# A change to a kernel

A Trainium2 kernel in Tile for eight cores. Each change is traced through the code before it is run; then its result is given, and at the end why.

## The inputs

From the reference program:

~~~python
kernel_name = 'mk_perceiver_d1_seqx_r2_32679e'
~~~

The reference program's inputs, by name, type and shape, before any split over the cores:

~~~text
x: bfloat16 [8, 128, 512]
ctx_1024: bfloat16 [8, 2048, 512]
L0_xattn_wq: bfloat16 [512, 512]
L0_xattn_bq: bfloat16 [512]
L0_xattn_wk: bfloat16 [512, 512]
L0_xattn_bk: bfloat16 [512]
L0_xattn_wv: bfloat16 [512, 512]
L0_xattn_bv: bfloat16 [512]
L0_xattn_wo: bfloat16 [512, 512]
L0_xattn_bo: bfloat16 [512]
L0_attn_Wq: bfloat16 [1024, 512]
L0_attn_Wk: bfloat16 [1024, 512]
L0_attn_Wv: bfloat16 [1024, 512]
L0_attn_Wo: bfloat16 [512, 1024]
L0_attn_lq1: bfloat16 [16, 32]
L0_attn_lk1: bfloat16 [16, 32]
L0_attn_lq2: bfloat16 [16, 32]
L0_attn_lk2: bfloat16 [16, 32]
L0_attn_rms_scale: bfloat16 [64]
L0_ffn_gate_w: bfloat16 [512, 8]
L0_ffn_gate_b: bfloat16 [8]
L0_ffn_expert_w: bfloat16 [8, 512, 512]
L0_ffn_expert_b: bfloat16 [8, 512]
~~~

## The kernel

This version passes the check below.

~~~python
from concourse import mybir
import concourse.bass as bass
from concourse.masks import make_identity
FP = mybir.dt.float32
BF = mybir.dt.bfloat16
AF = mybir.ActivationFunctionType
ALU = mybir.AluOpType
AX = mybir.AxisListType
ET = mybir.EngineType
CORES = ("core_a", "core_b", "hbm")
def input_shard_spec():
    return {"x": (CORES, None, None), "ctx_1024": (CORES, None, None)}
def kernel(tc, ins, outs):
    nc = tc.nc
    with tc.tile_pool(name="sb", bufs=1) as sb, tc.tile_pool(name="rot", bufs=2) as rot, \
            tc.tile_pool(name="ps", bufs=1, space=bass.MemoryType.PSUM) as ps:
        with tc.manual_schedule(engines={ET.PE, ET.DVE, ET.Activation, ET.Pool}):
            fin = compute(tc, nc, ins, sb, rot, ps)
        every = sb.tile([128, 2, 8, 256], BF, name="every", tag="PT2")
        with tc.collective(replica_groups=[list(range(8))], shared_outs=[every[:]], sems=2) as cc:
            for i in range(2):
                cc.remote_dma_broadcast_einops(every[:, i], fin[i][:], remote_sem=cc.sems[i], repeat="R p f -> S p R f")
            for i in range(2):
                cc.wait_inc(cc.sems[i], 16, acquire=[every[:, i]])
                nc.sync.dma_start(out=outs[0][:, :, i * 256:(i + 1) * 256].rearrange("r p f -> p r f"), in_=every[:, i])
def compute(tc, nc, ins, sb, rot, ps):
    x_d = ins["x"][0]
    ctx_d = ins["ctx_1024"][0]
    D, NCH = 512, 4
    SC = 32.0 ** -0.5
    V_, A_, G_, mm = nc.vector, nc.scalar, nc.gpsimd, nc.tensor.matmul
    def wtile(shape=(128, 512), dt=FP):
        return ps.tile(list(shape), dt, name="w", tag="w", bufs=2)
    def stile(shape=(128, 512), dt=FP):
        return ps.tile(list(shape), dt, name="s", tag="s", bufs=5)
    def otile(shape=(128, 512), dt=FP):
        return ps.tile(list(shape), dt, name="o", tag="o", bufs=1)
    def hslice(i):
        return slice(i * 256, (i + 1) * 256)
    def load_T(name, src, pieces=1):
        rows, cols = src.shape
        t = sb.tile([128, cols // 128, rows], BF, name=name, tag=name)
        r = rows // pieces
        for i in range(pieces):
            nc.sync.dma_start_transpose(out=t[:, :, i * r:(i + 1) * r], in_=src[i * r:(i + 1) * r, :])
        return t
    zz = sb.tile([128, 512], BF, name="zz")
    V_.memset(zz[:], 0.0)
    x_sb = sb.tile([128, D], BF, name="x_sb")
    A_.dma_start(out=x_sb[:], in_=x_d)
    A_.preload_act_table_set("natural_log_exp_and_others")
    bqk = sb.tile([128, 2, 4], BF, name="bqk")
    wk_d = ins["L0_xattn_wk"]
    wkT = sb.tile([128, 4, 512], BF, name="wkT")
    nc.sync.dma_start_transpose(out=wkT[:, :, 0:256], in_=wk_d[0:256, :])
    cT = [load_T("cT0", ctx_d[0:512, :])]
    with nc.allow_non_contiguous_dma(reason="small bias"):
        nc.sync.dma_start(out=bqk[:, 1], in_=ins["L0_xattn_bk"].rearrange("(m p) -> p m", p=128))
        nc.sync.dma_start_transpose(out=wkT[:, :, 256:512], in_=wk_d[256:512, :])
        wvT = load_T("wvT", ins["L0_xattn_wv"][:, :])
        wqT = load_T("wqT", ins["L0_xattn_wq"][:, :])
        nc.sync.dma_start(out=bqk[:, 0], in_=ins["L0_xattn_bq"].rearrange("(m p) -> p m", p=128))
    for c in range(1, NCH):
        cT.append(load_T(f"cT{c}", ctx_d[c * 512:(c + 1) * 512, :]))
    woT = load_T("woT", ins["L0_xattn_wo"][:, :])
    aqT = load_T("aqT", ins["L0_attn_Wq"][:, :])
    akT = load_T("akT", ins["L0_attn_Wk"][:, :])
    avT = load_T("avT", ins["L0_attn_Wv"][:, :])
    aoT = load_T("aoT", ins["L0_attn_Wo"][:, :])
    ident = sb.tile([128, 128], BF, name="ident")
    make_identity(nc, ident[:])
    V = [sb.tile([128, 16, 33], BF, name=f"V{i}") for i in range(16)]
    for i in range(16):
        G_.memset(V[i][:, :, 32:33], 1.0)
    maskn = sb.tile([128, 4, 128], BF, name="maskn")
    G_.memset(maskn[:], 0.0)
    G_.affine_select(out=maskn[:], in_=maskn[:], pattern=[[0, 4], [1, 128]], compare_op=ALU.is_ge,
                     fill=-30000.0, base=0, channel_multiplier=-1)
    maskf = maskn[:].rearrange("p a b -> p (a b)")
    bo_r = sb.tile([1, D], BF, name="bo_r")
    G_.dma_start(out=bo_r[:], in_=ins["L0_xattn_bo"].rearrange("(o d) -> o d", o=1))
    bv_bc = sb.tile([128, D], BF, name="bv_bc")
    G_.dma_start(out=bv_bc[:], in_=ins["L0_xattn_bv"].rearrange("(o d) -> o d", o=1).broadcast_to([128, D]))
    lq = []
    for n in ("lq1", "lk1", "lq2", "lk2"):
        t = sb.tile([1, 16, 32], BF, name=n)
        G_.dma_start(out=t[:], in_=ins["L0_attn_" + n].rearrange("(o h) d -> o h d", o=1))
        lq.append(t)
    identn = sb.tile([128, 128], BF, name="identn")
    G_.tensor_scalar(identn[:], ident[:], -1.0, None, op0=ALU.mult)
    gb_r = sb.tile([1, 8], BF, name="gb_r")
    G_.dma_start(out=gb_r[:], in_=ins["L0_ffn_gate_b"].rearrange("(o d) -> o d", o=1))
    gw = sb.tile([128, 4, 8], BF, name="gw")
    G_.dma_start(out=gw[:], in_=ins["L0_ffn_gate_w"].rearrange("(k p) e -> p k e", p=128))
    eb = sb.tile([8, D], BF, name="eb")
    G_.dma_start(out=eb[:], in_=ins["L0_ffn_expert_b"][:, :])
    rs = sb.tile([128, 1], BF, name="rs")
    for i in range(2):
        G_.dma_start(out=rs[i * 64:(i + 1) * 64], in_=ins["L0_attn_rms_scale"].rearrange("(p o) -> p o", o=1))
    pr = []
    for a, b in ((0, 1), (2, 3)):
        t = rot.tile([1, 16, 32], FP, name="pr", tag="t2")
        G_.tensor_tensor(out=t[:], in0=lq[a][:], in1=lq[b][:], op=ALU.mult)
        pr.append(t)
    eps = sb.tile([128, 1], FP, name="eps")
    V_.memset(eps[:], 1e-5)
    ones1 = sb.tile([1, 128], FP, name="ones1")
    V_.memset(ones1[:], 1.0)
    ones1b = sb.tile([1, 128], BF, name="ones1b")
    V_.memset(ones1b[:], 1.0)
    onec = sb.tile([128, 1], BF, name="onec")
    V_.memset(onec[:], 1.0)
    def warm(s, n):
        for _ in range(n):
            mm(s[:], lhsT=zz[:, 0:128], rhs=zz[:], start=True, stop=False, skip_group_check=True)
    def fill_mask(s):
        mm(s[:], lhsT=ident[:], rhs=maskf, start=True, stop=False, skip_group_check=True)
    def ln_stats(parts, name):
        st = sb.tile([128, len(parts), 6], FP, name=name + "st")
        mv = sb.tile([128, 2], FP, name=name + "mv")
        rstd = sb.tile([128, 1], FP, name=name + "rs")
        for i, p in enumerate(parts):
            V_.bn_stats(out=st[:, i], in_=p)
        V_.bn_aggr(out=mv[:], in_=st[:])
        A_.activation(rstd[:], mv[:, 1:2], AF.Ln, bias=eps[:], scale=1.0)
        A_.activation(rstd[:], rstd[:], AF.Exp, scale=-0.5)
        return mv, rstd
    def ln_apply_T(parts, mv, rstd, name):
        h = sb.tile([128, 512], BF, name=name + "h", tag="lnh")
        hT = sb.tile([128, 4, 128], BF, name=name + "hT", tag="lnhT")
        xc = sb.tile([128, 256], FP, name=name + "xc", tag="lnxc")
        nmr = sb.tile([128, 1], FP, name=name + "nmr")
        V_.tensor_scalar(xc[:], parts[0], mv[:, 0:1], None, op0=ALU.subtract)
        V_.scalar_tensor_tensor(out=nmr[:], in0=mv[:, 0:1], scalar=-1.0, in1=rstd[:], op0=ALU.mult, op1=ALU.mult)
        V_.tensor_scalar(h[:, hslice(0)], xc[:], rstd[:], None, op0=ALU.mult)
        A_.activation(h[:, hslice(1)], parts[1], AF.Identity, bias=nmr[:], scale=rstd[:])
        for i in range(2):
            p = (otile, stile)[i]((128, 2, 128), BF)
            for k in range(2):
                kk = i * 2 + k
                nc.tensor.transpose(p[:, k], h[:, kk * 128:(kk + 1) * 128], ident[:])
            V_.tensor_copy(hT[:, 2 * i:2 * i + 2], p[:])
        return hT
    warm(stile(), 9)
    qT = sb.tile([128, 4, 128], BF, name="qT")
    KT = [[sb.tile([128, 512], BF, name=f"KT{c}_{m}") for m in range(4)] for c in range(NCH)]
    PTc = [sb.tile([128, 16, 4, 128], BF, name=f"PT{c}", tag=f"PT{c}") for c in range(NCH)]
    bqkf = sb.tile([128, 2, 4], FP, name="bqkf")
    def K_mm(g):
        c, m = divmod(g, 4)
        kp = stile() if g < 2 else wtile()
        for k in range(4):
            mm(kp[:], lhsT=wkT[:, k, m * 128:(m + 1) * 128], rhs=cT[c][:, k], start=(k == 0), stop=(k == 3))
        return kp
    def K_unit(g, kp=None):
        c, m = divmod(g, 4)
        kp = kp or K_mm(g)
        if g < 4:
            A_.activation(KT[c][m][:], kp[:], AF.Identity, bias=bqkf[:, 1, m:m + 1])
        else:
            V_.tensor_scalar(KT[c][m][:], kp[:], bqkf[:, 1, m:m + 1], None, op0=ALU.add)
    def V_unit(kt):
        c, t = divmod(kt, 4)
        vp = wtile()
        for k in range(4):
            mm(vp[:], lhsT=cT[c][:, k, t * 128:(t + 1) * 128], rhs=wvT[:, k], start=(k == 0), stop=(k == 3))
        V_.tensor_tensor(out=V[kt][:, :, 0:32], in0=vp[:].rearrange("p (h d) -> p h d", d=32),
                         in1=bv_bc[:].rearrange("p (h d) -> p h d", d=32), op=ALU.add)
    def S_batch(g):
        c, m = divmod(g, 4)
        s = [stile() for _ in range(4)]
        for t in range(4):
            for j in range(4):
                r = slice(32 * j, 32 * j + 32)
                mm(s[j][:, t * 128:(t + 1) * 128], lhsT=KT[c][m][r, t * 128:(t + 1) * 128],
                   rhs=qT[r, m], start=True, stop=True)
        for j in range(4):
            A_.activation(PTc[c][:, m * 4 + j], s[j][:].rearrange("p (a b) -> p a b", b=128), AF.Exp, scale=SC)
    O = [None, None]
    okf = sb.tile([128, 64], BF, name="okf")
    okv = sb.tile([128, 64], FP, name="okv")
    okc = sb.tile([128, 64], FP, name="okc")
    rl = okv[:, 0:16].unsqueeze(2)
    def clamp(a, b):
        G_.tensor_scalar(okc[:, a:b], okv[:, a:b], 2.0 ** -60, 2.0 ** 60, op0=ALU.max, op1=ALU.min)
    def PV_unit(kt, g=0, heads=range(8)):
        c, t = divmod(kt, 4)
        if O[g] is None:
            O[g] = (otile, stile)[g]()
        for hh in heads:
            h = g * 8 + hh
            mm(O[g][:, hh * 33:(hh + 1) * 33], lhsT=PTc[c][:, h, t], rhs=V[kt][:, h],
               start=(kt == 0 and hh == 0), stop=(kt == 15), skip_group_check=True)
    mv, rstd = ln_stats([x_sb[:]], "ln1")
    kp01 = [K_mm(0), K_mm(1)]
    h1T = ln_apply_T([x_sb[:, hslice(0)], x_sb[:, hslice(1)]], mv, rstd, "ln1")
    V_.tensor_copy(bqkf[:, 1], bqk[:, 1])
    K_unit(0, kp01[0])
    K_unit(1, kp01[1])
    K_unit(2)
    K_unit(3)
    V_unit(0)
    V_.tensor_copy(bqkf[:, 0], bqk[:, 0])
    qp = stile((128, 4, 128))
    for m in range(4):
        for k in range(4):
            mm(qp[:, m], lhsT=wqT[:, k, m * 128:(m + 1) * 128], rhs=h1T[:, k], start=(k == 0), stop=(k == 3))
    V_.tensor_tensor(out=qT[:], in0=qp[:], in1=bqkf[:, 0].unsqueeze(2).broadcast_to([128, 4, 128]), op=ALU.add)
    V_unit(1)
    plan = ["V2 V3", "K4 V4", "K5 V5", "K6 V6", "K7 V7", "K8 V8", "K9 P0 P1 P2", "K10 V9", "K11 V10", "K12 V11",
            "K13 P3 P4 P5", "K14 V12", "K15 V13", "V14 P6 P7 P8", "V15 P9 P10 P11", ""]
    for g in range(16):
        S_batch(g)
        for u in plan[g].split():
            {"K": K_unit, "V": V_unit, "P": PV_unit}[u[0]](int(u[1:]))
        if g == 6:
            sm = [sb.tile([1, 16], FP, name=f"sm{i}") for i in range(2)]
            ex = [sb.tile([1, 16], FP, name=f"ex{i}") for i in range(2)]
            V_.reduce_sum(out=sm[0][:], in_=pr[0][:], axis=AX.X)
        if g == 7:
            V_.reduce_sum(out=sm[1][:], in_=pr[1][:], axis=AX.X)
        if g == 9:
            for i in range(2):
                A_.activation(ex[i][:], sm[i][:], AF.Exp)
        if g == 10:
            rsf = sb.tile([128, 1], FP, name="rsf")
            V_.tensor_scalar(rsf[:], rs[:], 1.0 - 0.8, None, op0=ALU.mult)
            lam1 = sb.tile([1, 2, 16], FP, name="lam1")
            V_.scalar_tensor_tensor(out=lam1[:, 0], in0=ex[0][:], scalar=0.8, in1=ex[1][:], op0=ALU.add, op1=ALU.subtract)
            V_.scalar_tensor_tensor(out=lam1[:, 1], in0=lam1[:, 0], scalar=-1.0, in1=lam1[:, 0], op0=ALU.mult, op1=ALU.max)
            V_.tensor_scalar(lam1[:, 1], lam1[:, 1], 1.0, None, op0=ALU.add)
            V_.reciprocal(lam1[:, 1], lam1[:, 1])
    ewt = [sb.tile([128, 4, 4, 512], BF, name=f"ew{i}", tag=f"PT{i}") for i in range(2)]
    ew = [ewt[e // 4][:, e % 4] for e in range(8)]
    for e in range(8):
        nc.sync.dma_start(out=ew[e], in_=ins["L0_ffn_expert_w"][e].rearrange("(k p) d -> p k d", p=128))
    co = sb.tile([128, 16, 32], BF, name="co")
    cof = co[:].rearrange("p h d -> p (h d)")
    coT = sb.tile([128, 4, 128], BF, name="coT")
    xw = [wtile((128, 256)) for _ in range(2)]
    def resid(i):
        mm(xw[i][:], lhsT=ident[:], rhs=x_sb[:, hslice(i)], start=True, stop=False, skip_group_check=True)
        mm(xw[i][:], lhsT=ones1b[:], rhs=bo_r[:, hslice(i)], start=False, stop=False, skip_group_check=True)
    def norm(g):
        og = O[g][:, 0:264].rearrange("p (h d) -> p h d", d=33)
        hs = slice(g * 8, g * 8 + 8)
        V_.reciprocal(rl[:, hs], og[:, :, 32:33])
        V_.tensor_tensor(out=co[:, hs], in0=og[:, :, 0:32], in1=rl[:, hs].broadcast_to([128, 8, 32]), op=ALU.mult)
    def tr(g):
        p = otile((128, 2, 128), BF)
        for k in range(2):
            kk = g * 2 + k
            nc.tensor.transpose(p[:, k], cof[:, kk * 128:(kk + 1) * 128], ident[:])
        V_.tensor_copy(coT[:, 2 * g:2 * g + 2], p[:])
    def wo(hg, i):
        mm(xw[i][:], lhsT=coT[:, hg], rhs=woT[:, hg, hslice(i)], start=False, stop=(hg == 3), skip_group_check=True)
    for kt in range(8):
        PV_unit(kt, 1)
    for kt in range(12, 16):
        PV_unit(kt, 0)
    norm(0)
    for kt in range(8, 12):
        PV_unit(kt, 1)
    for kt in range(12, 16):
        PV_unit(kt, 1, range(4))
    tr(0)
    for kt in range(12, 16):
        PV_unit(kt, 1, range(4, 8))
    norm(1)
    clamp(0, 16)
    resid(0)
    resid(1)
    lam2 = sb.tile([128, 2, 16], FP, name="lam2")
    lps = stile((128, 2, 16))
    mm(lps[:], lhsT=ones1[:], rhs=lam1[:], start=True, stop=True)
    A_.activation(lam2[:], lps[:], AF.Copy)
    lam, la = lam2[:, 0], lam2[:, 1]
    tr(1)
    S2 = [stile() for _ in range(4)]
    for i in range(2):
        wo(0, i)
        wo(1, i)
    for i in range(2):
        wo(2, i)
        wo(3, i)
    xwa = [p[:] for p in xw]
    mv, rstd = ln_stats(xwa, "ln2")
    for j in (0, 1, 2, 3, 0, 1, 2, 3):
        fill_mask(S2[j])
    h2T = ln_apply_T(xwa, mv, rstd, "ln2")
    x1h = sb.tile([128, D], BF, name="x1h")
    x1l = sb.tile([128, D], BF, name="x1l")
    for i in range(2):
        A_.activation(x1h[:, hslice(i)], xw[i][:], AF.Copy)
        V_.tensor_tensor(out=x1l[:, hslice(i)], in0=xw[i][:], in1=x1h[:, hslice(i)], op=ALU.subtract)
    aq = sb.tile([128, 8, 128], BF, name="aq")
    ak = sb.tile([128, 8, 128], BF, name="ak")
    V2 = sb.tile([128, 1024], BF, name="V2")
    P2 = sb.tile([128, 8, 4, 128], BF, name="P2", tag="PT3")
    def qk_unit(half, dst, w, pt, eng):
        p = pt((128, 4, 128))
        for kh in range(2):
            for mi in range(4):
                m = half * 4 + mi
                for k in range(2 * kh, 2 * kh + 2):
                    mm(p[:, mi], lhsT=w[:, k, m * 128:(m + 1) * 128], rhs=h2T[:, k],
                       start=(k == 0 and mi == 0), stop=(k == 3), skip_group_check=True)
        if eng is A_:
            A_.activation(dst[:, half * 4:half * 4 + 4], p[:], AF.Copy)
        else:
            V_.tensor_copy(dst[:, half * 4:half * 4 + 4], p[:])
    def v_unit(half, pt):
        p = pt()
        for k in range(4):
            mm(p[:], lhsT=h2T[:, k], rhs=avT[:, k, half * 512:(half + 1) * 512], start=(k == 0), stop=(k == 3))
        V_.tensor_tensor(out=V2[:, half * 512:(half + 1) * 512].rearrange("p (h d) -> p h d", d=64),
                         in0=p[:].rearrange("p (h d) -> p h d", d=64),
                         in1=la[:, half * 8:half * 8 + 8].unsqueeze(2).broadcast_to([128, 8, 64]), op=ALU.mult)
    def s2_unit(half, S):
        for mi in range(4):
            for j in range(4):
                r = slice(32 * j, 32 * j + 32)
                m = half * 4 + mi
                mm(S[j][:, mi * 128:(mi + 1) * 128], lhsT=ak[r, m], rhs=aq[r, m], start=False, stop=(mi == 3), skip_group_check=True)
        for j in (1, 3, 0, 2):
            A_.activation(P2[:, half * 4 + j], S[j][:].rearrange("p (a b) -> p a b", b=128), AF.Exp, scale=SC)
    oc = sb.tile([128, 16, 64], BF, name="oc")
    ocf = oc[:].rearrange("p h d -> p (h d)")
    ocT = sb.tile([128, 8, 128], BF, name="ocT")
    yw = None
    post = [None, None]
    def pv2(half):
        hs = slice(half * 8, half * 8 + 8)
        Lp = [wtile((128, 8)) for _ in range(2)]
        Oh = [(otile if half == 0 and i == 0 else stile)() for i in range(2)]
        r2 = sb.tile([128, 8], FP, name=f"r2{half}")
        l1s = sb.tile([128, 8], FP, name=f"l1s{half}")
        t2 = rot.tile([128, 512], BF, name="t2", tag="t2b")
        for comp in (1, 0):
            for j in (comp, comp + 2):
                for mi in range(4):
                    hl = 2 * mi + j // 2
                    mm(Lp[comp][:, hl:hl + 1], lhsT=P2[:, half * 4 + j, mi], rhs=onec[:],
                       start=(j < 2 and mi == 0), stop=True, skip_group_check=True)
            if comp == 1:
                ks = slice(16 + half * 16, 24 + half * 16)
                V_.reciprocal(okv[:, ks], Lp[1][:])
                V_.tensor_tensor(out=r2[:], in0=okv[:, ks], in1=lam[:, hs], op=ALU.mult)
            else:
                V_.tensor_tensor(out=r2[:], in0=r2[:], in1=Lp[0][:], op=ALU.mult)
                A_.activation(okv[:, half * 16 + 24:half * 16 + 32], Lp[0][:], AF.Copy)
                V_.tensor_tensor(out=l1s[:], in0=Lp[0][:], in1=la[:, hs], op=ALU.mult)
                G_.tensor_tensor(out=l1s[:], in0=l1s[:], in1=l1s[:], op=ALU.mult)
                clamp(16 + half * 16, 32 + half * 16)
            for j in (comp, comp + 2):
                for mi in range(4):
                    hl = 2 * mi + j // 2
                    h = half * 8 + hl
                    mm(Oh[comp][:, hl * 64:(hl + 1) * 64], lhsT=P2[:, half * 4 + j, mi], rhs=V2[:, h * 64:(h + 1) * 64],
                       start=(j < 2 and mi == 0), stop=(comp == 1), skip_group_check=True)
        V_.tensor_tensor(out=t2[:].rearrange("p (h d) -> p h d", d=64), in0=Oh[1][:].rearrange("p (h d) -> p h d", d=64),
                         in1=r2[:].unsqueeze(2).broadcast_to([128, 8, 64]), op=ALU.mult)
        sq = rot.tile([128, 8, 64], BF, name="sq", tag="sq")
        post[half] = (Oh[0], t2, sq, l1s)
    def sub2(half):
        o, t2, sq, l1s = post[half]
        mm(o[:], lhsT=identn[:], rhs=t2[:], start=False, stop=True, skip_group_check=True)
        A_.activation(sq[:], o[:].rearrange("p (h d) -> p h d", d=64), AF.Square)
    def rms2(half):
        o, t2, sq, l1s = post[half]
        ss = okv[:, 48 + half * 8:56 + half * 8]
        V_.reduce_sum(out=ss, in_=sq[:], axis=AX.X)
        V_.scalar_tensor_tensor(out=ss, in0=l1s[:], scalar=64e-5, in1=ss, op0=ALU.mult, op1=ALU.add)
        rr = sb.tile([128, 8], FP, name=f"rr{half}")
        A_.activation(rr[:], ss, AF.Ln, scale=1.0 / 64)
        A_.activation(rr[:], rr[:], AF.Exp, scale=-0.5)
        clamp(48 + half * 8, 56 + half * 8)
        return rr
    def oc2(half, rr):
        o = post[half][0]
        V_.tensor_tensor(out=oc[:, half * 8:half * 8 + 8], in0=o[:].rearrange("p (h d) -> p h d", d=64),
                         in1=rr[:].unsqueeze(2).broadcast_to([128, 8, 64]), op=ALU.mult)
    def tr2(half):
        p = stile((128, 4, 128), BF)
        for k in range(4):
            kk = half * 4 + k
            nc.tensor.transpose(p[:, k], ocf[:, kk * 128:(kk + 1) * 128], ident[:])
        A_.activation(ocT[:, half * 4:half * 4 + 2], p[:, 0:2], AF.Copy, scale=rsf[:])
        V_.tensor_scalar(ocT[:, half * 4 + 2:half * 4 + 4], p[:, 2:4], rsf[:], None, op0=ALU.mult)
    qk_unit(0, aq, aqT, otile, A_)
    qk_unit(0, ak, akT, stile, V_)
    qk_unit(1, aq, aqT, wtile, V_)
    s2_unit(0, S2)
    qk_unit(1, ak, akT, wtile, V_)
    v_unit(0, otile)
    S3 = [stile() for _ in range(4)]
    for j in (1, 3, 0, 2):
        fill_mask(S3[j])
    s2_unit(1, S3)
    pv2(0)
    v_unit(1, stile)
    pv2(1)
    x2w = [wtile((128, 256)) for _ in range(2)]
    yw = stile()
    sub2(0)
    for i in range(2):
        mm(x2w[i][:], lhsT=ident[:], rhs=x1h[:, hslice(i)], start=True, stop=False, skip_group_check=True)
        mm(x2w[i][:], lhsT=ident[:], rhs=x1l[:, hslice(i)], start=False, stop=False, skip_group_check=True)
    sub2(1)
    rr0 = rms2(0)
    rr1 = rms2(1)
    V_.tensor_tensor(out=okf[:], in0=okv[:], in1=okc[:], op=ALU.is_equal)
    flag = sb.tile([1, 1], mybir.dt.int32, name="flag")
    fp = otile((1, 64))
    mm(fp[:], lhsT=onec[:], rhs=okf[:], start=True, stop=True)
    oc2(0, rr0)
    oc2(1, rr1)
    fs = sb.tile([1, 64], FP, name="fs")
    fa = sb.tile([1, 1], FP, name="fa")
    A_.activation(fs[:], fp[:], AF.Copy, accum_out=fa[:])
    A_.activation(flag[:], fa[:], AF.Copy)
    warm(yw, 8)
    tr2(0)
    tr2(1)
    for i in range(2):
        for k in range(4):
            mm(x2w[i][:], lhsT=ocT[:, k], rhs=aoT[:, k, hslice(i)], start=False, stop=False, skip_group_check=True)
    for i in range(2):
        for k in range(4, 8):
            mm(x2w[i][:], lhsT=ocT[:, k], rhs=aoT[:, k, hslice(i)], start=False, stop=(k == 7), skip_group_check=True)
    rv = nc.values_load(flag[:], engines=[ET.PE, ET.DVE, ET.Activation], min_val=0, max_val=8192)
    with tc.If(rv < 8192):
        mm(x2w[0][:, 0:128], lhsT=ident[:], rhs=ident[:], start=True, stop=True, skip_group_check=True)
        A_.activation(oc[:, 0], x2w[0][:, 0:64], AF.Copy)
        V_.tensor_copy(h2T[:, 0], oc[:, 0:2])
    x2a = [p[:] for p in x2w]
    mv, rstd = ln_stats(x2a, "ln3")
    warm(yw, 6)
    h3T = ln_apply_T(x2a, mv, rstd, "ln3")
    gp = stile((128, 8))
    mm(gp[:], lhsT=ones1b[:], rhs=gb_r[:], start=True, stop=False, skip_group_check=True)
    for k in range(4):
        mm(gp[:], lhsT=h3T[:, k], rhs=gw[:, k], start=False, stop=(k == 3), skip_group_check=True)
    gm = sb.tile([128, 1], FP, name="gm")
    V_.reduce_max(out=gm[:], in_=gp[:], axis=AX.X, negate=True)
    ge = sb.tile([128, 8], FP, name="ge")
    gs = sb.tile([128, 1], FP, name="gs")
    A_.activation(ge[:], gp[:], AF.Exp, bias=gm[:], accum_out=gs[:])
    V_.tensor_scalar(gs[:], gs[:], 0.1, None, op0=ALU.mult)
    wsel = sb.tile([128, 8], FP, name="wsel")
    ws = sb.tile([128, 1], FP, name="ws")
    V_.scalar_tensor_tensor(out=wsel[:], in0=ge[:], scalar=gs[:], in1=ge[:], op0=ALU.is_ge, op1=ALU.mult, accum_out=ws[:])
    wz = sb.tile([128, 1], FP, name="wz")
    V_.scalar_tensor_tensor(out=wz[:], in0=ws[:], scalar=0.0, in1=ws[:], op0=ALU.is_equal, op1=ALU.add)
    V_.reciprocal(wz[:], wz[:])
    wb = sb.tile([128, 8], BF, name="wb")
    V_.tensor_scalar(wb[:], wsel[:], wz[:], None, op0=ALU.mult)
    V_.tensor_scalar(wsel[:], wsel[:], wz[:], None, op0=ALU.mult)
    wT = sb.tile([8, 128], BF, name="wT")
    fin = [sb.tile([128, 256], BF, name=f"fin{i}") for i in range(2)]
    ys = []
    def ffn_mm(n):
        i, e = divmod(n, 8)
        y = (otile if n in (7, 13) else stile)((128, 256))
        for k in range(4):
            mm(y[:], lhsT=h3T[:, k], rhs=ew[e][:, k, hslice(i)], start=(k == 0), stop=(k == 3))
        ys.append(y)
    for n in range(5):
        ffn_mm(n)
    wTp = otile((8, 128), BF)
    nc.tensor.transpose(wTp[:], wb[:], ident[:])
    base = sb.tile([128, 2, 256], FP, name="base", tag="cT1")
    ffn_mm(5)
    tmps = [sb.tile([128, 4, 256], FP, name=f"tmp{i}", tag=f"cT{2 + i}") for i in range(2)]
    used = {"z": 0, "pacc": 0, "accA": 0, "accB": 0}
    def ptile(tag):
        k = list(used).index(tag)
        used[tag] += 1
        return tmps[k // 2][:, k % 2 * 2 + used[tag] % 2]
    z0, z3 = ptile("z"), ptile("z")
    A_.activation(z0, ys[0][:], AF.Copy, scale=wsel[:, 0:1])
    A_.activation(wT[:], wTp[:], AF.Copy)
    A_.activation(z3, ys[3][:], AF.Copy, scale=wsel[:, 3:4])
    P0 = ptile("pacc")
    G_.tensor_tensor(out=P0, in0=z0, in1=z3, op=ALU.add)
    for i in range(2):
        mm(x2w[i][:], lhsT=wT[:], rhs=eb[:, hslice(i)], start=False, stop=True, skip_group_check=True)
        A_.activation(base[:, i], x2w[i][:], AF.Copy)
    P1 = ptile("pacc")
    G_.tensor_tensor(out=P1, in0=P0, in1=base[:, 0], op=ALU.add)
    for i in range(2):
        A = B = C = None
        P = base[:, 1] if i else P1
        for e in range(8):
            n = i * 8 + e
            w = wsel[:, e:e + 1]
            y = ys[n][:]
            if e in (0, 3):
                if i == 1:
                    z = ptile("z")
                    A_.activation(z, y, AF.Copy, scale=w)
                    p2 = ptile("pacc")
                    G_.tensor_tensor(out=p2, in0=z, in1=P, op=ALU.add)
                    P = p2
            elif e in (1, 2):
                t = ptile("acc" + "AB"[e - 1])
                V_.tensor_scalar(t, y, w, None, op0=ALU.mult)
                A, B = (t, B) if e == 1 else (A, t)
            elif e == 4:
                t = ptile("accB")
                V_.scalar_tensor_tensor(out=t, in0=y, scalar=w, in1=B, op0=ALU.mult, op1=ALU.add)
                B = t
            else:
                t = ptile("accA" if e != 6 else "accB")
                V_.scalar_tensor_tensor(out=t, in0=y, scalar=w, in1=A if e != 6 else B, op0=ALU.mult, op1=ALU.add)
                if e == 6:
                    B = t
                else:
                    A = t
                if e == (7, 5)[i]:
                    t = ptile("accB")
                    V_.tensor_tensor(out=t, in0=B, in1=P, op=ALU.add)
                    B = t
            if n + 6 < 16:
                ffn_mm(n + 6)
        V_.tensor_tensor(out=fin[i][:], in0=A, in1=B, op=ALU.add)
    return fin
~~~

## The check

Each version is built for the chip and then run in the instruction-level simulator with its race detector on. The run must end, and the outputs must be finite and agree with the reference within bounds. A version can fail by a data race, a semaphore race, a deadlock, NaN or inf, wrong values, a read of memory that it has not written, or a refusal by the build. The simulator fills memory that was never written with NaN and refuses most reads of bytes that still belong to an earlier tile. Tile gives a tile its slot at its first write; tiles of one tag take their slots in the order in which the code first writes them, while other ready work may be reordered; a deadlock over slots is found when the kernel is built.

## Change 1, to the kernel above

~~~diff
--- before.py
+++ after.py
@@ -75,7 +75,7 @@
     maskn = sb.tile([128, 4, 128], BF, name="maskn")
     G_.memset(maskn[:], 0.0)
     G_.affine_select(out=maskn[:], in_=maskn[:], pattern=[[0, 4], [1, 128]], compare_op=ALU.is_ge,
-                     fill=-30000.0, base=0, channel_multiplier=-1)
+                     fill=-1e30, base=0, channel_multiplier=-1)
     maskf = maskn[:].rearrange("p a b -> p (a b)")
     bo_r = sb.tile([1, D], BF, name="bo_r")
     G_.dma_start(out=bo_r[:], in_=ins["L0_xattn_bo"].rearrange("(o d) -> o d", o=1))
@@ -297,22 +297,22 @@
     ak = sb.tile([128, 8, 128], BF, name="ak")
     V2 = sb.tile([128, 1024], BF, name="V2")
     P2 = sb.tile([128, 8, 4, 128], BF, name="P2", tag="PT3")
-    def qk_unit(half, dst, w, pt, eng):
+    def qk_unit(half, dst, w, pt, eng, hT):
         p = pt((128, 4, 128))
         for kh in range(2):
             for mi in range(4):
                 m = half * 4 + mi
                 for k in range(2 * kh, 2 * kh + 2):
-                    mm(p[:, mi], lhsT=w[:, k, m * 128:(m + 1) * 128], rhs=h2T[:, k],
+                    mm(p[:, mi], lhsT=w[:, k, m * 128:(m + 1) * 128], rhs=hT[:, k],
                        start=(k == 0 and mi == 0), stop=(k == 3), skip_group_check=True)
         if eng is A_:
             A_.activation(dst[:, half * 4:half * 4 + 4], p[:], AF.Copy)
         else:
             V_.tensor_copy(dst[:, half * 4:half * 4 + 4], p[:])
-    def v_unit(half, pt):
+    def v_unit(half, pt, hT):
         p = pt()
         for k in range(4):
-            mm(p[:], lhsT=h2T[:, k], rhs=avT[:, k, half * 512:(half + 1) * 512], start=(k == 0), stop=(k == 3))
+            mm(p[:], lhsT=hT[:, k], rhs=avT[:, k, half * 512:(half + 1) * 512], start=(k == 0), stop=(k == 3))
         V_.tensor_tensor(out=V2[:, half * 512:(half + 1) * 512].rearrange("p (h d) -> p h d", d=64),
                          in0=p[:].rearrange("p (h d) -> p h d", d=64),
                          in1=la[:, half * 8:half * 8 + 8].unsqueeze(2).broadcast_to([128, 8, 64]), op=ALU.mult)
@@ -387,52 +387,131 @@
             nc.tensor.transpose(p[:, k], ocf[:, kk * 128:(kk + 1) * 128], ident[:])
         A_.activation(ocT[:, half * 4:half * 4 + 2], p[:, 0:2], AF.Copy, scale=rsf[:])
         V_.tensor_scalar(ocT[:, half * 4 + 2:half * 4 + 4], p[:, 2:4], rsf[:], None, op0=ALU.mult)
-    qk_unit(0, aq, aqT, otile, A_)
-    qk_unit(0, ak, akT, stile, V_)
-    qk_unit(1, aq, aqT, wtile, V_)
+    def softmax_rows(parts, Pm, l, name):
+        n = len(parts)
+        mx = rot.tile([128, 4], FP, name=name + "mx", tag="emx")
+        nb = rot.tile([128, 1], FP, name=name + "nb", tag="enb")
+        for c in range(n):
+            V_.reduce_max(out=mx[:, c:c + 1], in_=parts[c], axis=AX.X)
+        V_.reduce_max(out=nb[:], in_=mx[:, 0:n], axis=AX.X)
+        V_.tensor_scalar(nb[:], nb[:], -SC, None, op0=ALU.mult)
+        for c in range(n):
+            A_.activation(Pm[c], parts[c], AF.Exp, scale=SC, bias=nb[:], accum_out=l[:, c:c + 1])
+    def exact():
+        scr = sb.tile([128, 2, 16, 128], BF, name="scr", tag="PT3")
+        Pm, Pt = scr[:, 0], scr[:, 1]
+        lx = sb.tile([128, 4], FP, name="lx")
+        rx = sb.tile([128, 3], FP, name="rx")
+        for h in range(16):
+            m, j = divmod(h, 4)
+            r = slice(32 * j, 32 * j + 32)
+            s = [stile() for _ in range(4)]
+            for c in range(4):
+                mm(s[c][:], lhsT=qT[r, m], rhs=KT[c][m][r], start=True, stop=True)
+            softmax_rows([t[:] for t in s], [Pm[:, 4 * c:4 * c + 4].rearrange("p a b -> p (a b)") for c in range(4)], lx, f"ex{h}")
+            for c in range(4):
+                p = stile((128, 4, 128), BF)
+                for t in range(4):
+                    nc.tensor.transpose(p[:, t], Pm[:, 4 * c + t], ident[:])
+                V_.tensor_copy(Pt[:, 4 * c:4 * c + 4], p[:])
+            o = otile((128, 33))
+            for kt in range(16):
+                mm(o[:], lhsT=Pt[:, kt], rhs=V[kt][:, h], start=(kt == 0), stop=(kt == 15))
+            V_.reciprocal(rx[:, 0:1], o[:, 32:33])
+            V_.tensor_scalar(co[:, h], o[:, 0:32], rx[:, 0:1], None, op0=ALU.mult)
+        for g in range(2):
+            tr(g)
+        x1a = [p[:] for p in x2w]
+        for i in range(2):
+            mm(x1a[i], lhsT=ident[:], rhs=x_sb[:, hslice(i)], start=True, stop=False, skip_group_check=True)
+            mm(x1a[i], lhsT=ones1b[:], rhs=bo_r[:, hslice(i)], start=False, stop=False, skip_group_check=True)
+            for k in range(4):
+                mm(x1a[i], lhsT=coT[:, k], rhs=woT[:, k, hslice(i)], start=False, stop=(k == 3), skip_group_check=True)
+        mv, rstd = ln_stats(x1a, "ln2e")
+        hT = ln_apply_T(x1a, mv, rstd, "ln2e")
+        for i in range(2):
+            A_.activation(x1h[:, hslice(i)], x1a[i], AF.Copy)
+            V_.tensor_tensor(out=x1l[:, hslice(i)], in0=x1a[i], in1=x1h[:, hslice(i)], op=ALU.subtract)
+        for half in range(2):
+            qk_unit(half, aq, aqT, stile, V_, hT)
+            qk_unit(half, ak, akT, stile, V_, hT)
+            v_unit(half, stile, hT)
+        la2 = sb.tile([128, 16], FP, name="la2")
+        V_.scalar_tensor_tensor(out=la2[:], in0=la, scalar=64e-5, in1=la, op0=ALU.mult, op1=ALU.mult)
+        of = sb.tile([128, 2, 64], FP, name="of")
+        for h in range(16):
+            for comp in range(2):
+                m, j = divmod(2 * h + comp, 4)
+                r = slice(32 * j, 32 * j + 32)
+                s = stile((128, 128))
+                mm(s[:], lhsT=maskn[:, 0], rhs=ident[:], start=True, stop=False, skip_group_check=True)
+                mm(s[:], lhsT=aq[r, m], rhs=ak[r, m], start=False, stop=True, skip_group_check=True)
+                softmax_rows([s[:]], [Pm[:, comp]], lx, f"es{h}{comp}")
+                V_.reciprocal(rx[:, comp:comp + 1], lx[:, 0:1])
+                p = stile((128, 128), BF)
+                nc.tensor.transpose(p[:], Pm[:, comp], ident[:])
+                V_.tensor_copy(Pt[:, comp], p[:])
+                o = otile((128, 64))
+                mm(o[:], lhsT=Pt[:, comp], rhs=V2[:, h * 64:(h + 1) * 64], start=True, stop=True)
+                V_.tensor_scalar(of[:, comp], o[:], rx[:, comp:comp + 1], None, op0=ALU.mult)
+            V_.tensor_scalar(of[:, 1], of[:, 1], lam[:, h:h + 1], None, op0=ALU.mult)
+            V_.tensor_tensor(out=of[:, 0], in0=of[:, 0], in1=of[:, 1], op=ALU.subtract)
+            V_.tensor_tensor(out=of[:, 1], in0=of[:, 0], in1=of[:, 0], op=ALU.mult)
+            V_.reduce_sum(out=rx[:, 2:3], in_=of[:, 1], axis=AX.X)
+            V_.tensor_tensor(out=rx[:, 2:3], in0=rx[:, 2:3], in1=la2[:, h:h + 1], op=ALU.add)
+            A_.activation(rx[:, 2:3], rx[:, 2:3], AF.Ln, scale=1.0 / 64)
+            A_.activation(rx[:, 2:3], rx[:, 2:3], AF.Exp, scale=-0.5)
+            V_.tensor_scalar(oc[:, h], of[:, 0], rx[:, 2:3], None, op0=ALU.mult)
+        x1_to_x2()
+        for half in range(2):
+            tr2(half)
+        wo2()
+    def x1_to_x2():
+        for i in range(2):
+            mm(x2w[i][:], lhsT=ident[:], rhs=x1h[:, hslice(i)], start=True, stop=False, skip_group_check=True)
+            mm(x2w[i][:], lhsT=ident[:], rhs=x1l[:, hslice(i)], start=False, stop=False, skip_group_check=True)
+    def wo2():
+        for half in range(2):
+            for i in range(2):
+                for k in range(half * 4, half * 4 + 4):
+                    mm(x2w[i][:], lhsT=ocT[:, k], rhs=aoT[:, k, hslice(i)], start=False, stop=(k == 7), skip_group_check=True)
+    qk_unit(0, aq, aqT, otile, A_, h2T)
+    qk_unit(0, ak, akT, stile, V_, h2T)
+    qk_unit(1, aq, aqT, wtile, V_, h2T)
     s2_unit(0, S2)
-    qk_unit(1, ak, akT, wtile, V_)
-    v_unit(0, otile)
+    qk_unit(1, ak, akT, wtile, V_, h2T)
+    v_unit(0, otile, h2T)
     S3 = [stile() for _ in range(4)]
     for j in (1, 3, 0, 2):
         fill_mask(S3[j])
     s2_unit(1, S3)
     pv2(0)
-    v_unit(1, stile)
+    v_unit(1, stile, h2T)
     pv2(1)
     x2w = [wtile((128, 256)) for _ in range(2)]
     yw = stile()
     sub2(0)
-    for i in range(2):
-        mm(x2w[i][:], lhsT=ident[:], rhs=x1h[:, hslice(i)], start=True, stop=False, skip_group_check=True)
-        mm(x2w[i][:], lhsT=ident[:], rhs=x1l[:, hslice(i)], start=False, stop=False, skip_group_check=True)
+    x1_to_x2()
     sub2(1)
     rr0 = rms2(0)
     rr1 = rms2(1)
+    oc2(0, rr0)
+    oc2(1, rr1)
+    warm(yw, 8)
     V_.tensor_tensor(out=okf[:], in0=okv[:], in1=okc[:], op=ALU.is_equal)
+    tr2(0)
+    tr2(1)
     flag = sb.tile([1, 1], mybir.dt.int32, name="flag")
+    fs = sb.tile([1, 64], FP, name="fs")
+    fa = sb.tile([1, 1], FP, name="fa")
     fp = otile((1, 64))
     mm(fp[:], lhsT=onec[:], rhs=okf[:], start=True, stop=True)
-    oc2(0, rr0)
-    oc2(1, rr1)
-    fs = sb.tile([1, 64], FP, name="fs")
-    fa = sb.tile([1, 1], FP, name="fa")
     A_.activation(fs[:], fp[:], AF.Copy, accum_out=fa[:])
     A_.activation(flag[:], fa[:], AF.Copy)
-    warm(yw, 8)
-    tr2(0)
-    tr2(1)
-    for i in range(2):
-        for k in range(4):
-            mm(x2w[i][:], lhsT=ocT[:, k], rhs=aoT[:, k, hslice(i)], start=False, stop=False, skip_group_check=True)
-    for i in range(2):
-        for k in range(4, 8):
-            mm(x2w[i][:], lhsT=ocT[:, k], rhs=aoT[:, k, hslice(i)], start=False, stop=(k == 7), skip_group_check=True)
+    wo2()
     rv = nc.values_load(flag[:], engines=[ET.PE, ET.DVE, ET.Activation], min_val=0, max_val=8192)
-    with tc.If(rv < 8192):
-        mm(x2w[0][:, 0:128], lhsT=ident[:], rhs=ident[:], start=True, stop=True, skip_group_check=True)
-        A_.activation(oc[:, 0], x2w[0][:, 0:64], AF.Copy)
-        V_.tensor_copy(h2T[:, 0], oc[:, 0:2])
+    with tc.If(rv < 9000):
+        exact()
     x2a = [p[:] for p in x2w]
     mv, rstd = ln_stats(x2a, "ln3")
     warm(yw, 6)
~~~

### Trace

1. Hunks in order.
 - `fill=-1e30` changes the masked entries of `maskn` (BF).
 - `qk_unit` and `v_unit` take an `hT` argument in place of `h2T`.
 - New `softmax_rows`, with `rot` tags `emx` and `enb`. New `exact()`, with `scr` on tag `PT3`, `lx`, `rx`, `la2`, `of`, PSUM tags `s` and `o`, `x2w`, and rewrites of `co`, `coT`, `x1h`, `x1l`, `aq`, `ak`, `V2`, `oc`, `ocT`. New helpers `x1_to_x2` and `wo2`.
 - `oc2`, `warm(yw, 8)` and `tr2` now come before the flag matmul.
 - `If(rv < 9000)` now guards `exact()`.

2. Branch. `okf` has 128×64 entries of 0 or 1, so the flag is at most 8192 and `rv < 9000` always holds. Every run executes `exact()`, and its result replaces the fast one in `x2w`. Engines loaded are PE, DVE and Activation. Does `exact()` touch Pool or a DMA? Its body and helpers (`softmax_rows`, `tr`, `ln_stats`, `ln_apply_T`, `qk_unit(..., V_, hT)`, `v_unit`, `x1_to_x2`, `tr2`, `wo2`) use only `V_`, `A_` and `nc.tensor`. `clamp` is not called. Closed. How the builder treats a bound above `max_val` is not printed.

3. Mask. Does -1e30 give Inf or NaN? It is in bf16 range. `fill_mask` multiplies it by 1 or 0, so sums stay finite. Exp receives about -1.8e29 and yields 0. `affine_select` keeps col - p >= 0, i.e. key <= query when keys lie on partitions. In `exact`, `lhsT=maskn[:, 0], rhs=ident[:]` gives the transpose, with queries on partitions. The diagonal survives, so the row maximum is finite.

4. Reordered tail. `fp = otile(...)` needs the only `o` slot, held by `post[0][0]`. Its last read is `oc2(0, rr0)`, now earlier in the code. `okc` is completed by the clamps in `rms2` before `is_equal`. PE runs warm, `tr2` transposes, `fp`, `wo2`; none waits on something behind it. `ocT` is written by `tr2` before `wo2`. Closed.

5. `s` slots in `exact`. `yw` is written by `warm(yw, 8)` and again by `warm(yw, 6)` after the If, so one of five slots stays held. Four remain.
 - h=0: `s[0..3]` take all four. The first `p = stile(...)` needs one back. `s[0]` is read by `reduce_max` and Exp, both issued before it and independent of `p`, so it is released.
 - Each `p` is freed by its `tensor_copy`. h=7 and h=15 repeat this.

 Would a strict ring reach `yw` and stall? Earlier code holds all four `S2` tiles while the LN tile and then the `ak` tile both use the fifth slot. That forces reuse of a free slot, not a ring. Closed.

6. `o` and `w` slots. `fp` ends with the `fs` read. Each cross-attention head's `o` ends with `V_.tensor_scalar(co[:, h], ...)`, and each differential-attention `o` with `V_.tensor_scalar(of[:, comp], ...)`. `tr(0)`, `tr(1)` and LN's first half are sequential. `x2w` holds both `w` slots, and `exact` allocates no `w` tile (`qk_unit` is given `stile`). No cycle.

7. SBUF slots. `scr` is 2·16·128·2 = 8192 B in a 16384 B slot. `P2` was last read by `pv2(1)`. `ln2e` takes `lnhT` from `h2T`, last read by `v_unit(1, stile, h2T)`; no later line names `h2T`. `KT`, `V`, `qT`, `x_sb`, `bo_r`, `woT` sit on their own tags and still hold data. `lam2` likewise.

8. Space. Large groups: PT 65536, weights 16384 + 24576 + 8192, cT 16384, KT 16384, V 16896: 164352 B. Rotating tiles 8192, `lq` 4096, LN tiles 3072. `aq`, `ak`, `V2`, `oc`, `ocT`, `x1h`, `x1l`: 12288. `co`, `coT`, `qT`, `zz`, `x_sb`, `bo_r`, `bv_bc`, `eb`, `maskn`, `fin`: 10240. Remaining small tiles about 4200. The total is near 206440. Additions: `of` 512, `la2` 64, `lx` and `rx` 64, LN 160, `emx` and `enb` 128: 928, giving about 207370. The Trainium skill's SBUF page gives roughly 208 KiB usable, 212992 B. It fits.

9. Cross attention values. h=0: m=0, j=0, rows 0–31; h=6: m=1, j=2, rows 64–95; h=15: m=3, j=3, rows 96–127. `lhsT=qT[r, m]` [32,128] and `KT[c][m][r]` [32,512] give queries by keys in one 2 KiB bank. The fast path stores head `m * 4 + j`, which agrees. `Pm` block 4c+t is transposed to `Pt[:, 4c+t]`, matching `V[kt]`, kt=4c+t. Column 32 of `V` is ones, so `o[:, 32:33]` is the sum. All 16 blocks are written before they are read.

10. Residual. Each half starts with `start=True` over its own bank, adds the bias and four `woT` products, and stops. LN, `x1h` and `x1l` read it before `x1_to_x2` restarts the bank. `x1l` has one PSUM input and one SBUF input, legal on VectorE.

11. Differential attention. `divmod(2 * h + comp, 4)`: h=0 gives (0,0),(0,1); h=5 gives (2,2),(2,3); h=15 gives (7,2),(7,3). The fast path has h = half*8 + 2*mi + j//2 and comp = j%2, the same map. `of[:, 0]` becomes la·(A0 − lam·A1), since `V2` carries `la`. Adding `64e-5`·la² before the 1/64 scale makes `la` cancel in the normalised result, as in `rms2`. `rx` columns 0 and 1 are written before use, and column 2 before its add.

12. Do the mask matmul and the 32-row matmul into one bank collide? The Trainium skill's PSUM page reports collisions between different row tiles. Here the first uses all 128 rows, including row group j, so the two share rows and are not disjoint tiles running side by side. Later writes to that bank wait for its readers. No race follows.

13. Operands and names. `accum_out` goes to fp32 `lx`; `mx[:, 0:n]` is written for each c below n. The transposes are BF into BF PSUM with 128 columns. `x1_to_x2` and `wo2` are defined before `exact()` is called. `Exp`, `Ln`, `Copy` and `Identity` are used earlier. All two-input vector operands start at partition 0.

14. Weighing. No fault follows from the printed lines. The riskiest new access is the fifth `stile` per head with `yw` held; the Exp of `s[0]` inside `softmax_rows`, issued before it, closes that. What remains is the builder's handling of many tiles inside the If and of the bound 9000. The forecast is a pass, with the exact path producing the reference values.

Verdict before the run: it passes the check (chance of passing: 77 in 100).

### Result

The version deadlocked.

~~~text
concourse.bass_interp.DeadlockException: Deadlock detected!
Tile V2_1229 (needed by I-1330, InstTensorTensor from kernel.py::316) is waiting for a slot of tag 'V2' (without tag= or offset=, a tile's tag is its name) of pool 'sb' (bufs=1); all of that tag's slots are held by V2_145.
If the tiles on a line above must be live at the same time, raise bufs= for their tag or give some of them another tag.
Core 0, ins I-1374, InstReciprocal from kernel.py::347 deadlocked waiting for instruction I-1330, InstTensorTensor from kernel.py::316 to start in instruction I-1374
Core 0, ins I-1375, InstTensorTensor from kernel.py::348 deadlocked waiting for instruction I-1374, InstReciprocal from kernel.py::347 to complete in instruction I-1375
Core 0, ins I-1376, InstMatmult from kernel.py::359 deadlocked waiting for instruction I-1330, InstTensorTensor from kernel.py::316 to complete in instruction I-1376
Core 0, ins I-1377, InstMatmult from kernel.py::359 deadlocked waiting for instruction I-1330, InstTensorTensor from kernel.py::316 to complete in instruction I-1377
Core 0, ins I-1377, InstMatmult from kernel.py::359 deadlocked waiting for instruction I-1376, InstMatmult from kernel.py::359 to start in instruction I-1377
Core 0, ins I-1378, InstMatmult from kernel.py::359 deadlocked waiting for instruction I-1377, InstMatmult from kernel.py::359 to start in instruction I-1378
Core 0, ins I-1379, InstMatmult from kernel.py::359 deadlocked waiting for in
~~~

## Trying a fix

The message says that V2_1229, first written by the `tensor_tensor` at line 316 in `v_unit`, waits for the one slot of tag 'V2', held by V2_145. A tile without a tag takes its name: `name=f"V{i}"` with i = 2 gives `V[2]` the same tag as the [128, 1024] tile `V2`. In the kernel before, `V[2]` was last read by `PV_unit(2, 1)`, ahead of `v_unit(0, ...)`. The change's `rhs=V[kt][:, h]` in `exact()` reads it again, after `v_unit`, so its release stands behind the write that needs it. The waits of I-1374 to I-1377 follow from I-1330; the message is cut after I-1379. The two must live together, so `V2` needs another slot. Tag `cT0` has 4096 B, `V2` needs 2048 B, and `K_mm` and `V_unit` read `cT[0]` last, long before. The other names printed show no such clash with data that `exact()` reads.

~~~diff
--- before.py
+++ after.py
@@ -296,5 +296,5 @@
     aq = sb.tile([128, 8, 128], BF, name="aq")
     ak = sb.tile([128, 8, 128], BF, name="ak")
-    V2 = sb.tile([128, 1024], BF, name="V2")
+    V2 = sb.tile([128, 1024], BF, name="V2", tag="cT0")
     P2 = sb.tile([128, 8, 4, 128], BF, name="P2", tag="PT3")
     def qk_unit(half, dst, w, pt, eng, hT):
~~~

`V[2]` keeps tag 'V2' to itself through `exact()`, and `V2` takes a slot whose reads ended with the key and value projections of chunk 0; `base` and `tmp` use `cT1` to `cT3`, so nothing later competes. No space is added, since the 'V2' slot shrinks from 2048 B to 1056 B. What remains is a fault that the deadlock hid: slots inside the If, SBUF space or the values of the exact path, none of which shows one on recount. Chance of passing: 82 in 100.

The patched version deadlocked.

~~~text
concourse.bass_interp.DeadlockException: Deadlock detected!
Tile s_1548 (needed by I-1544, BassTileConditionalBlock from kernel.py::513) is waiting for a slot of tag 's' (without tag= or offset=, a tile's tag is its name) of pool 'ps' (bufs=5); only 1 of that tag's slots is held (by s_1463), but this control-flow block can't start until as many are free as its body uses.
If the tiles on a line above must be live at the same time, raise bufs= for their tag or give some of them another tag.
Core 0, ins I-3368, InstBNStats from kernel.py::123 deadlocked waiting for instruction I-3360, InstMatmult from kernel.py::477 to complete in instruction I-3368
Core 0, ins I-3368, InstBNStats from kernel.py::123 deadlocked waiting for instruction I-1544, BassTileConditionalBlock from kernel.py::513 to start in instruction I-3368
[cut]
~~~

### A second try, on top of the first

The first cause held: the wait on 'V2' is gone, and a fault that it hid shows. The conditional block at line 513 cannot start until as many 's' slots are free as its body uses; s_1463 holds one of the five. It is likely `yw`, the only `stile` tile used on both sides of the If: `warm(yw, 8)` before, `warm(yw, 6)` after. `exact()` allocates `s[0..3]`, then `p` and many more tiles of this tag, so the body uses all five slots, while step 5 made do with four by counting a slot returned by `s[0]`. The block waits for `yw`, whose last writes stand behind the block; the `bn_stats` of `ln3` waits with it, and the rest is cut. All five slots must be free at the If. Nothing reads `yw`, so the second warm can take a fresh tile, as `warm(stile(), 9)` does. `fp` leaves 'o' first, and `x2w` holds 'w', which the body never allocates.

~~~diff
--- before.py
+++ after.py
@@ -515,5 +515,5 @@
     x2a = [p[:] for p in x2w]
     mv, rstd = ln_stats(x2a, "ln3")
-    warm(yw, 6)
+    warm(stile(), 6)
     h3T = ln_apply_T(x2a, mv, rstd, "ln3")
     gp = stile((128, 8))
~~~

`yw` now ends with `warm(yw, 8)`, before the If, and the two `tr2` tiles end with their copies, so all five 's' slots are free when the block starts. The fresh tile is first written after the block and freed once its six matmuls end; the later 's' tiles follow it in code order. No PSUM or SBUF is added. The remaining risk is a first check of the exact path's accesses and values, which no earlier run reached. Chance of passing: 80 in 100.

The patched version passed the check.

The run confirms both moves: `V2` on `cT0` and a fresh tile for the second warm. It also bears out the reading of s_1463 as `yw`. The patch cures the deadlocks for the check, and `exact()` still runs every time; the patched version was not run on a chip. It gives up nothing that the change set out to do. A name of its own for `V2` would serve too, for 1056 B more than the failing version.

## Why change 1 failed

Two rules decide. By the message's own rule, a tile without `tag=` or `offset=` takes its name as its tag, and in a pool with `bufs=1`, where the tile gives no `bufs=` of its own, a second tile of that tag waits for the first one's release. Before the change, every read of `V[2]` lay ahead of the first write of the other tile.

The second rule was hidden until the first was met: a conditional block starts only when as many slots of a tag are free as its body uses for the tiles that it allocates. Tile schedules what is inside an If as one unit, and `manual_schedule` keeps PE's instructions in the order written, so a tile that PE uses on both sides, as `yw` here, keeps its slot through the block. The old If body allocated no tile at all, so `yw` could stay live across it.

On a chip. The build stops while the instructions are being ordered, so no program exists and nothing reaches a chip.

The trace in hindsight. Step 7 went wrong: "`KT`, `V`, `qT`, `x_sb`, `bo_r`, `woT` sit on their own tags and still hold data." It assumed unique names. Expanding `f"V{i}"` at i=2 and comparing it with `name="V2"`, both without `tag=`, would have shown the shared slot. Step 9 relied on the same assumption when it matched `Pt[:, 4c+t]` to `V[kt]`.

Step 5 went wrong at its "Closed." "Four remain." is true, but the step took four free slots as enough and let the body of the If run with one slot held from outside. Its count of five live tiles, `yw` included, is sound for straight code, but the block had to find free every `s` slot that its body uses. The printed notes give the If as a discrete unit; the requirement on slots came with the second message.

Step 14's "No fault follows from the printed lines." is false because of step 7. It did name the right spot for the second fault, the fifth `stile` with `yw` held, and then dismissed it because the Exp of `s[0]` "closes that".

Step 8 counted 16896 B for `V` and another 2048 B for `V2`. In the failing version they share a slot of the larger size, so the sum was 1056 B too high. That was harmless to its conclusion.

To carry over. When a change reads an old tile later than before, expand every generated tile name in its pool and check whether other tiles of the same tag, by name or by `tag=`, are first written before that new read and need more slots than `bufs=` leaves. When it allocates tiles inside an If, check that the tiles held across it leave free as many slots of each tag as the body uses for the tiles that it allocates.
